# A change to a kernel

A Trainium2 kernel in Tile for eight cores. Each change is traced through the code before it is run; then its result is given, and at the end why.

## The inputs

From the reference program:

~~~python
kernel_name = 'mk_adaln_d1_jaxref_r8_d22552'
~~~

The reference program's inputs, by name, type and shape, before any split over the cores:

~~~text
L0_attn_hidden_states: bfloat16 [8, 256, 256]
L0_attn_Wq: bfloat16 [2048, 256]
L0_attn_bq: bfloat16 [2048]
L0_attn_Wk: bfloat16 [512, 256]
L0_attn_bk: bfloat16 [512]
L0_attn_Wv: bfloat16 [512, 256]
L0_attn_bv: bfloat16 [512]
L0_attn_Wo: bfloat16 [256, 2048]
L0_ffn_router_w: bfloat16 [16, 256]
L0_ffn_expert_bias: bfloat16 [16]
L0_ffn_gate_proj: bfloat16 [16, 256, 224]
L0_ffn_up_proj: bfloat16 [16, 256, 224]
L0_ffn_down_proj: bfloat16 [16, 224, 256]
L0_c: bfloat16 [8, 256]
L0_wmod: bfloat16 [256, 1536]
~~~

## The kernel

This version passes the check below.

~~~python
import concourse.bass as bass
import concourse.tile as tile
from concourse import mybir
from concourse.masks import make_identity
from concourse.replica_groups import get_cc_xor_peer_info
BF = mybir.dt.bfloat16
F32 = mybir.dt.float32
ALU = mybir.AluOpType
ACT = mybir.ActivationFunctionType
SH = ("core_a", "core_b", "hbm")
H, KVH, D, HID, S = 16, 4, 128, 256, 256
E, I = 16, 224
def input_shard_spec():
    return {
        "L0_attn_hidden_states": (SH, None, None),
        "L0_c": (SH, None),
    }
def kernel(tc, ins, outs):
    nc = tc.nc
    with tc.sbuf_pool(name="const", bufs=1) as cp, \
            tc.sbuf_pool(name="work", bufs=3) as wp, \
            tc.psum_pool(name="ps", bufs=2) as pp, \
            tc.manual_schedule():
        body(tc, nc, ins, outs, cp, wp, pp)
def body(tc, nc, ins, outs, cp, wp, pp):
    x_d = ins["L0_attn_hidden_states"]
    out_d = outs[0]
    def ps(tag, shape=(128, 512), dt=F32):
        return pp.tile(list(shape), dt, tag=tag, name="ps_" + tag, bufs=2)
    rot = [0]
    def nxt(shape=(128, 512), dt=F32):
        rot[0] += 1
        return ps("abr"[(rot[0] - 1) % 3], shape, dt)
    x_sb = cp.tile([128, 2, HID], BF, name="x_sb")
    nc.sync.dma_start(out=x_sb[:], in_=x_d[0].rearrange("(t p) h -> p t h", p=128))
    c_sb = cp.tile([2, 128], BF, name="c_sb")
    nc.scalar.dma_start(out=c_sb[:], in_=ins["L0_c"].rearrange("o (k p) -> (o k) p", p=128))
    wm1 = cp.tile([128, 2, 768], BF, name="wm1")
    wmod_r = ins["L0_wmod"].rearrange("(k p) m -> p k m", p=128)
    nc.sync.dma_start(out=wm1[:], in_=wmod_r[:, :, 0:768])
    fill = cp.tile([128, 512], BF, name="fill")
    nc.vector.memset(fill[:], 0.0)
    dmo = cp.tile([128, 1], F32, name="dmo")
    nc.scalar.activation(dmo[:], fill[:, 0:1], ACT.Exp)
    bias = cp.tile([128, 3072], BF, name="bias")
    nc.gpsimd.memset(bias[:, 0:1024], 0.0)
    nc.vector.memset(bias[:, 1024:3072], 0.0)
    for j, nm_ in enumerate(("L0_attn_bk", "L0_attn_bv", "L0_attn_bq")):
        w_ = (512, 512, 2048)[j]
        nc.scalar.dma_start(out=bias[0:1, 512 * j:512 * j + w_], in_=ins[nm_].rearrange("(o d) -> o d", o=1))
    wk = cp.tile([128, 2, 512], BF, name="wk")
    wv = cp.tile([128, 2, 512], BF, name="wv")
    wq = cp.tile([128, 2, 2048], BF, name="wq")
    wo = cp.tile([128, H, HID], BF, name="wo")
    wm2 = cp.tile([128, 2, 768], BF, name="wm2")
    gw = cp.tile([128, 2, E, I], BF, name="gw")
    uw = cp.tile([128, 2, E, I], BF, name="uw")
    dw = cp.tile([128, 28, HID], BF, name="dw")
    rw_r = cp.tile([16, HID], BF, name="rw_r")
    ebb = cp.tile([128, 16], BF, name="ebb")
    nc.sync.dma_start_transpose(out=wk[:], in_=ins["L0_attn_Wk"][:, :])
    nc.sync.dma_start_transpose(out=wv[:], in_=ins["L0_attn_Wv"][:, :])
    for i in range(2):
        nc.sync.dma_start_transpose(out=wq[:, :, 1024 * i:1024 * i + 1024],
                                    in_=ins["L0_attn_Wq"][1024 * i:1024 * i + 1024, :])
    for i in range(2):
        nc.sync.dma_start_transpose(out=wo[:, 8 * i:8 * i + 8, :],
                                    in_=ins["L0_attn_Wo"][:, 1024 * i:1024 * i + 1024])
    nc.sync.dma_start(out=wm2[:], in_=wmod_r[:, :, 768:1536])
    dflat = ins["L0_ffn_down_proj"].rearrange("e i h -> (e i) h").rearrange("(q m c) h -> q m c h", q=4, c=7)
    dw_v = dw[:].rearrange("p (q c) h -> p q c h", q=4)
    for a in range(2):
        for q in (2 * a, 2 * a + 1):
            es = slice(4 * q, 4 * q + 4)
            for w_, nm_ in ((gw, "L0_ffn_gate_proj"), (uw, "L0_ffn_up_proj")):
                src = ins[nm_].rearrange("e (p k) i -> k p e i", k=2)
                for k in range(2):
                    nc.sync.dma_start(out=w_[:, k, es, :], in_=src[k, :, es, :])
        for q in (2 * a, 2 * a + 1):
            nc.sync.dma_start(out=dw_v[:, q], in_=dflat[q])
    def chunks(w_, q, k):
        v_ = w_[:, k, 4 * q:4 * q + 4, :].rearrange("p e i -> p (e i)")
        return v_.rearrange("p (m c) -> p c m", c=7)
    ident = cp.tile([128, 128], BF, name="ident")
    make_identity(nc, ident[:])
    epst = cp.tile([128, 1], F32, name="epst")
    nc.gpsimd.memset(epst[:], 1e-5)
    mone = cp.tile([128, 2], F32, name="mone")
    nc.gpsimd.memset(mone[:], -1.0)
    mhalf = cp.tile([128, 2], F32, name="mhalf")
    nc.gpsimd.memset(mhalf[:], -0.5)
    ones = cp.tile([128, 256], BF, name="ones")
    nc.gpsimd.memset(ones[:], 1.0)
    def ln_rstd(mv, n):
        rs = wp.tile([128, n], F32, name=f"rs{n}")
        ve = wp.tile([128, n], F32, name=f"ve{n}")
        nc.gpsimd.tensor_scalar(ve[:], mv, 1e-5, None, op0=ALU.add)
        nc.gpsimd.tensor_tensor(rs[:], ve[:], mhalf[:, 0:n], ALU.pow)
        return rs
    def ln_xn(src, mean, rstd):
        xn = wp.tile([128, HID], BF, name="xn")
        nc.vector.tensor_scalar(xn[:], src, mean, rstd, op0=ALU.subtract, op1=ALU.mult)
        return xn
    def ln_T(xn, strided, tps):
        for k in range(2):
            v_ = xn[:].rearrange("p (m k) -> p k m", k=2)[:, k] if strided else xn[:, 128 * k:128 * k + 128]
            nc.tensor.transpose(tps[k][:], v_, ident[:])
    def ln_evac(tps, hT, t, mod):
        tok = slice(128 * t, 128 * t + 128)
        nc.vector.tensor_scalar(hT[0][:, tok], tps[0][:], mod[:, 2:3], mod[:, 0:1], op0=ALU.mult, op1=ALU.add)
        nc.scalar.activation(hT[1][:, tok], tps[1][:], ACT.Identity, bias=mod[:, 1:2], scale=mod[:, 3:4])
    def warm(n, w=512):
        w_ = ps("acc")
        for _ in range(n):
            nc.tensor.matmul(w_[:, 0:w], fill[:, 0:128], fill[:, 0:w], start=True, stop=True)
    warm(9, 256)
    cT = ps("r", (128, 2), BF)
    nc.tensor.transpose(cT[:], c_sb[:], ident[0:2, 0:2])
    warm(6, 256)
    st = wp.tile([128, 2, 6], F32, name="st")
    mvs, rss = [], []
    cm = wp.tile([128, 2], F32, name="cm")
    for t in range(2):
        mv = wp.tile([128, 2], F32, name="mv")
        nc.vector.bn_stats(st[:, t], x_sb[:, t, :])
        if t == 0:
            nc.vector.tensor_scalar(cm[:], cT[:], -80.0, None, op0=ALU.max)
        nc.vector.bn_aggr(mv[:], st[:, t])
        mvs.append(mv)
        rss.append(ln_rstd(mv[:, 1:2], 1))
    ec = wp.tile([128, 2], F32, name="ec")
    nc.scalar.activation(ec[:], cm[:], ACT.Exp, scale=-1.0)
    ec1 = wp.tile([128, 2], F32, name="ec1")
    nc.vector.tensor_scalar(ec1[:], ec[:], 1.0, None, op0=ALU.add)
    scu = cp.tile([128, 2], F32, name="scu")
    nc.vector.tensor_copy(scu[:], cT[:])
    rc = cp.tile([128, 2], F32, name="rc")
    nc.vector.reciprocal(rc[:], ec1[:])
    scT = cp.tile([128, 2, 1], BF, name="scT")
    nc.vector.tensor_tensor(scT[:, :, 0], scu[:], rc[:], ALU.mult)
    scL = cp.tile([128, 2, 1], BF, name="scL")
    def gate_cols(x_, n):
        s_ = wp.tile([128, n], F32, name=f"gs{n}")
        nc.gpsimd.tensor_scalar(s_[:], x_[:], 0.0, 2.0, op0=ALU.is_ge, op1=ALU.mult)
        nc.gpsimd.tensor_scalar(s_[:], s_[:], -1.0, None, op0=ALU.add)
        m_ = wp.tile([128, n], F32, name=f"gm{n}")
        nc.gpsimd.tensor_tensor(m_[:], x_[:], s_[:], ALU.mult)
        nc.gpsimd.tensor_scalar(m_[:], m_[:], 0.25, None, op0=ALU.max)
        g_ = wp.tile([128, n], F32, name=f"gc{n}")
        nc.gpsimd.tensor_tensor(g_[:], m_[:], s_[:], ALU.mult)
        return g_
    def split_cols(g_, n):
        gh = wp.tile([128, n, 1], BF, name=f"gh{n}")
        nc.gpsimd.tensor_copy(gh[:, :, 0], g_[:])
        gl = wp.tile([128, n, 1], BF, name=f"gl{n}")
        nc.gpsimd.tensor_tensor(gl[:, :, 0], g_[:], gh[:, :, 0], ALU.subtract)
        return gh, gl
    def gate_rows(gh, gl, n, tag, name):
        return gate_ev(gate_mm(gh, gl, n, ps(tag, (128, n, 128))), n, name)
    def gate_mm(gh, gl, n, gp):
        for j in range(n):
            nc.tensor.matmul(gp[:, j, :], gh[:, j].broadcast_to([128, 128]), ident[:], start=True, stop=False)
            nc.tensor.matmul(gp[:, j, :], gl[:, j].broadcast_to([128, 128]), ident[:], start=False, stop=True)
        return gp
    def gate_ev(gp, n, name):
        gg = cp.tile([128, n * 128], F32, name=name)
        nc.scalar.copy(gg[:], gp[:].rearrange("p j h -> p (j h)"))
        return gg
    def mod_mm(p, w, views, parts):
        for j, v_ in enumerate(views):
            todo = [(k, q) for k in range(2) for q in parts]
            for n, (k, q) in enumerate(todo):
                nc.tensor.matmul(p[:, j:j + 1], v_(w[:, k]), q[:, k], start=(n == 0), stop=(n == len(todo) - 1))
    def mod_evac(p, name):
        m = cp.tile([128, 4], F32, name=name)
        nc.vector.tensor_copy(m[:, 0:2], p[:, 0:2])
        nc.vector.tensor_scalar(m[:, 2:4], p[:, 2:4], 1.0, None, op0=ALU.add)
        return m
    pA = ps("r", (128, 4))
    mod_mm(pA, wm1, [lambda w, c0=c0: w[:, c0:c0 + 128] for c0 in (0, 128, 256, 384)], (scT,))
    warm(1, 128)
    hT = [cp.tile([128, S], BF, name=f"hT{k}") for k in range(2)]
    sk = cp.tile([128, 2, 512], BF, name="sk")
    v = cp.tile([128, 2, 512], BF, name="v")
    kps, vps = [], []
    def proj(t, tag, w_, b_, lst):
        p = ps(tag)
        for k in range(2):
            nc.tensor.matmul(p[:], hT[k][:, 128 * t:128 * t + 128], w_[:, k, :], start=(k == 0), stop=False)
        nc.tensor.matmul(p[:], ones[:, 0:128], b_, start=False, stop=True)
        lst.append(p)
    def k_mm(t):
        proj(t, "acc", wk, bias[:, 0:512], kps)
    def v_mm(t):
        proj(t, "b", wv, bias[:, 512:1024], vps)
    def kv_mm(t):
        k_mm(t)
        v_mm(t)
    def xn1(t):
        return ln_xn(x_sb[:, t, :], mvs[t][:, 0:1], rss[t][:])
    def xT(t, xn):
        tp = [ps(tag, (128, 128), BF) for tag in "ar"]
        ln_T(xn, False, tp)
        ln_evac(tp, hT, t, modA)
    xn = xn1(0)
    modA = mod_evac(pA, "modA")
    scf = wp.tile([128, 2], F32, name="scf")
    nc.vector.tensor_tensor(scf[:], scu[:], rc[:], ALU.mult)
    xT(0, xn)
    xn = xn1(1)
    nc.vector.tensor_tensor(scL[:, :, 0], scf[:], scT[:, :, 0], ALU.subtract)
    k_mm(0)
    xT(1, xn)
    pG = ps("r", (128, 2))
    mod_mm(pG, wm1, [lambda w, c0=c0: w[:, c0:c0 + 128] for c0 in (512, 640)], (scT, scL))
    v_mm(0)
    k_mm(1)
    v_mm(1)
    mk = wp.tile([128, 512], F32, name="mk")
    eks = [wp.tile([128, 512], BF, name=f"ek{t}") for t in range(2)]
    nc.vector.tensor_scalar(mk[:], kps[0][:], 0.0, None, op0=ALU.min)
    every = [cp.tile([128, 8, HID], BF, name=f"every{t}") for t in range(2)]
    nc.gpsimd.memset(every[0][:], 0.0)
    gax = wp.tile([128, 2], F32, name="gax")
    nc.vector.tensor_copy(gax[:], pG[:])
    gah, gal = split_cols(gate_cols(gax, 2), 2)
    nc.gpsimd.dma_start(out=rw_r[:], in_=ins["L0_ffn_router_w"][:, :])
    nc.gpsimd.dma_start(out=ebb[:], in_=ins["L0_ffn_expert_bias"][:].partition_broadcast(128))
    nc.scalar.activation(eks[0][:], mk[:], ACT.Exp)
    nc.vector.tensor_copy(v[:, 0, :], vps[0][:])
    rk = wp.tile([128, 512], F32, name="rk")
    nc.scalar.activation(rk[:], kps[1][:], ACT.Relu, scale=-1.0)
    nc.scalar.activation(eks[1][:], rk[:], ACT.Exp, scale=-1.0)
    def k_elu(t):
        nc.vector.scalar_tensor_tensor(sk[:, t, :], kps[t][:], 1.0, eks[t][:], op0=ALU.add, op1=ALU.max)
    k_elu(0)
    nc.vector.tensor_copy(v[:, 1, :], vps[1][:])
    sq = cp.tile([128, H, S], BF, name="sq")
    aT = cp.tile([128, H, S], BF, name="aT")
    mw = cp.tile([128, H, HID], BF, name="mw")
    wog = cp.tile([128, H, HID], BF, name="wog")
    xqs, yqs, eqs, nms, nes, rns, rbs, mps = {}, {}, {}, {}, {}, {}, {}, {}
    def q_mm(p):
        qp = ps("a", (128, 2, S))
        for i in range(2):
            cols = slice(128 * (2 * p + i), 128 * (2 * p + i) + 128)
            for k in range(2):
                nc.tensor.matmul(qp[:, i, :], wq[:, k, cols], hT[k][:], start=(k == 0), stop=False)
            nc.tensor.matmul(qp[:, i, :], bias[:, 1024 + cols.start:1024 + cols.stop], ones[:], start=False, stop=True)
        return qp
    def q_xq(p, qp, eng="act"):
        xq = wp.tile([128, 2, S], BF, name="xq", bufs=6)
        if eng == "dve":
            nc.vector.tensor_scalar(xq[:], qp[:], 1.0, None, op0=ALU.add)
        else:
            nc.scalar.activation(xq[:], qp[:], ACT.Copy, bias=1.0)
        xqs[p] = xq
    def q_yq(p):
        yq = wp.tile([128, 2, S], BF, name="yq", bufs=4)
        nc.vector.tensor_scalar(yq[:], xqs[p][:], -1.0, 0.0, op0=ALU.add, op1=ALU.min)
        yqs[p] = yq
    def q_exp(p):
        eq = wp.tile([128, 2, S], BF, name="eq", bufs=4)
        nc.scalar.activation(eq[:], yqs[p][:], ACT.Exp)
        eqs[p] = eq
    def q_max(p):
        nc.vector.tensor_tensor(sq[:, 2 * p:2 * p + 2, :], xqs[p][:], eqs[p][:], ALU.max)
    def a_nm(p):
        g = p // 2
        nm = ps("r", (128, 4))
        for i in range(2):
            for t in range(2):
                nc.tensor.matmul(nm[:, 2 * i + t:2 * i + t + 1], sq[:, 2 * p + i, 128 * t:128 * t + 128],
                                 ksum[:, g:g + 1], start=True, stop=True)
        nms[p] = nm
    def a_ne(p):
        ne = wp.tile([128, 4], F32, name="ne")
        nc.vector.tensor_scalar(ne[:], nms[p][:], 1e-6, None, op0=ALU.add)
        nes[p] = ne
    def a_rn(p):
        ne = nes[p]
        rn = wp.tile([128, 4, 1], BF, name="rn")
        with nc.allow_low_precision("bf16 operand of the broadcast matmul"):
            nc.vector.reciprocal(rn[:, :, 0], ne[:])
        rns[p] = rn
    def a_m(p):
        mp = ps("b")
        nc.tensor.matmul(mp[:], kvT[:, p // 2, :], wog[:, 2 * p:2 * p + 2, :].rearrange("p i h -> p (i h)"),
                         start=True, stop=True)
        mps[p] = mp
    def a_mev(p):
        nc.scalar.copy(mw[:, 2 * p:2 * p + 2, :].rearrange("p i h -> p (i h)"), mps[p][:])
    def wo_gate(p):
        nc.gpsimd.tensor_tensor(wog[:, 2 * p:2 * p + 2, :], wo[:, 2 * p:2 * p + 2, :],
                                gga[:].unsqueeze(1).broadcast_to([128, 2, HID]), ALU.mult)
    def a_rb(p):
        rb = ps("r" if p < 5 else "a", (128, 4, 128))
        for j in range(4):
            nc.tensor.matmul(rb[:, j, :], rns[p][:, j].broadcast_to([128, 128]), ident[:], start=True, stop=True)
        rbs[p] = rb
    def a_mul(p, t=None):
        tok = slice(0, S) if t is None else slice(128 * t, 128 * t + 128)
        nc.vector.tensor_tensor(aT[:, 2 * p:2 * p + 2, tok], sq[:, 2 * p:2 * p + 2, tok],
                                rbs[p][:].rearrange("p (i t) s -> p i (t s)", i=2)[:, :, tok], ALU.mult)
    def a_res(t):
        nc.tensor.matmul(acc[t][:], ident[:], x_sb[:, t, :], start=True, stop=False)
    acc = []
    def a_wo(p, t):
        for i in range(2):
            h = 2 * p + i
            nc.tensor.matmul(acc[t][:], aT[:, h, 128 * t:128 * t + 128], mw[:, h, :], start=False, stop=(h == H - 1))
    kvT = cp.tile([128, KVH, 128], BF, name="kvT")
    ksum = cp.tile([128, KVH], BF, name="ksum")
    q_xq(0, q_mm(0))
    qp1 = q_mm(1)
    gga = gate_rows(gah, gal, 2, "r", "gga")
    q_yq(0)
    k_elu(1)
    q_exp(0)
    q_xq(1, qp1)
    qp2 = q_mm(2)
    ksp = ps("r", (128, KVH))
    for g in range(KVH):
        for t in range(2):
            nc.tensor.matmul(ksp[:, g:g + 1], sk[:, t, 128 * g:128 * g + 128], ones[:, 0:1],
                             start=(t == 0), stop=(t == 1))
    kvp = ps("b", (128, KVH, 128))
    for g in range(KVH):
        gs_ = slice(128 * g, 128 * g + 128)
        for t in range(2):
            nc.tensor.matmul(kvp[:, g, :], v[:, t, gs_], sk[:, t, gs_], start=(t == 0), stop=(t == 1))
    nc.vector.tensor_copy(ksum[:], ksp[:])
    q_max(0)
    q_yq(1)
    q_xq(2, qp2)
    q_exp(1)
    q_yq(2)
    qps = {3: q_mm(3)}
    nc.gpsimd.memset(every[1][:], 0.0)
    for p in range(8):
        wo_gate(p)
    acc += [ps("acc", (128, HID)) for _ in range(2)]
    def mod_late():
        pB = ps("b", (128, 6))
        v2 = lambda c0, k: (lambda w: w[:, c0:c0 + 256].rearrange("p (m k) -> p k m", k=2)[:, k])
        mod_mm(pB[:, 0:4], wm2, [v2(0, 0), v2(0, 1), v2(256, 0), v2(256, 1)], (scT,))
        v1 = lambda c0: (lambda w: w[:, c0:c0 + 128])
        mod_mm(pB[:, 4:6], wm2, [v1(512), v1(640)], (scT, scL))
        gbx = wp.tile([128, 2], F32, name="gbx")
        nc.scalar.copy(gbx[:], pB[:, 4:6])
        modB = cp.tile([128, 4], F32, name="modB")
        nc.scalar.copy(modB[:, 0:2], pB[:, 0:2])
        nc.scalar.activation(modB[:, 2:4], pB[:, 2:4], ACT.Copy, bias=1.0)
        return modB, gbx
    def router_weights():
        rp = ps("b", (128, 2, 16), BF)
        for k in range(2):
            nc.tensor.transpose(rp[:, k, :], rw_r[:].rearrange("e (m k) -> e k m", k=2)[:, k], ident[0:16, 0:16])
        rw = cp.tile([128, 2, 16], BF, name="rw")
        nc.vector.tensor_copy(rw[:], rp[:])
        return rw
    def gate_b():
        nonlocal gbh, gbl
        gb4 = wp.tile([128, 4], F32, name="gb4")
        gbc = gate_cols(gbx, 2)
        nc.gpsimd.tensor_copy(gb4[:, 0:2], gbc[:])
        nc.gpsimd.tensor_tensor(gb4[:, 2:4], gbc[:], mone[:], ALU.pow)
        gbh, gbl = split_cols(gb4, 4)
    gbh = gbl = None
    m_at = {1: (0,), 2: (1,), 4: (2,), 5: (3, 4), 6: (5, 6), 7: (7,)}
    wo_at = {4: (0, 1), 5: (2,), 6: (3, 4), 7: (5,)}
    a_nm(0)
    for s in range(8):
        ms = list(m_at.get(s, ()))
        if s + 2 < 8:
            q_exp(s + 2)
        if s + 1 < 8:
            q_max(s + 1)
        a_ne(s)
        if s + 3 < 8:
            q_xq(s + 3, qps[s + 3])
        if s == 0:
            nc.scalar.copy(kvT[:], kvp[:])
        if s >= 5:
            a_rn(s)
        if s > 0:
            a_mul(s - 1)
        if s < 5:
            a_rn(s)
        if s + 3 < 8:
            q_yq(s + 3)
        if s + 4 < 8:
            qps[s + 4] = q_mm(s + 4)
        if s >= 5:
            a_m(ms[0])
            a_mev(ms[0])
            del ms[0]
        if s + 1 < 8:
            a_nm(s + 1)
        if s == 3:
            modB, gbx = mod_late()
            gate_b()
        if s >= 5:
            a_rb(s)
        for p in ms:
            a_m(p)
            a_mev(p)
        if s == 4:
            a_res(0)
            a_res(1)
        for p in wo_at.get(s, ()):
            a_wo(p, 0)
        if s < 5:
            a_rb(s)
        if s == 7:
            nc.scalar.activation(dmo[:], epst[:], ACT.Sqrt)
    for t in range(2):
        a_mul(7, t)
    rw = router_weights()
    a_wo(6, 0)
    a_wo(7, 0)
    for p in range(8):
        a_wo(p, 1)
    x1 = cp.tile([128, 2, HID], F32, name="x1")
    x1h = cp.tile([128, 2, HID], BF, name="x1h")
    x1l = cp.tile([128, 2, HID], BF, name="x1l")
    h2T = [cp.tile([128, S], BF, name=f"h2T{k}") for k in range(2)]
    wrt = [cp.tile([128, 16, 32], BF, name=f"wrt{t}") for t in range(2)]
    wb = [cp.tile([128, 4, 1, 128], BF, name=f"wb{t}") for t in range(2)]
    def ln2_bn(t):
        st2 = wp.tile([128, 6], F32, name="st2")
        nc.vector.bn_stats(st2[:], acc[t][:])
        return st2
    def ln2_aggr(st2):
        mv2 = wp.tile([128, 2], F32, name="mv2")
        nc.vector.bn_aggr(mv2[:], st2[:])
        return mv2
    def ln2_xn(t, mv2, rs):
        return ln_xn(acc[t][:], mv2[:, 0:1], rs[:])
    def keep_x1(t):
        nc.scalar.copy(x1[:, t, :], acc[t][:])
    def split_x1(t):
        xg = wp.tile([128, HID], F32, name="xg")
        nc.gpsimd.tensor_tensor(xg[:], x1[:, t, :], ggb[:, 256:512], ALU.mult)
        nc.gpsimd.tensor_copy(x1h[:, t, :], xg[:])
        nc.gpsimd.tensor_tensor(x1l[:, t, :], xg[:], x1h[:, t, :], ALU.subtract)
    def r_logits(t):
        lp = nxt((128, 16))
        for k in range(2):
            nc.tensor.matmul(lp[:], h2T[k][:, 128 * t:128 * t + 128], rw[:, k, :], start=(k == 0), stop=False)
        nc.tensor.matmul(lp[:], ident[:], ebb[:], start=False, stop=True)
        return lp
    def r_max(lp):
        mx = wp.tile([128, 8], F32, name="mx")
        nc.vector.max(mx[:], lp[:])
        nm_ = wp.tile([128, 1], F32, name="nmx")
        nc.vector.tensor_scalar(nm_[:], mx[:, 0:1], -0.5, None, op0=ALU.mult)
        top = wp.tile([128, 16], F32, name="top")
        nc.vector.tensor_scalar(top[:], lp[:], mx[:, 3:4], None, op0=ALU.is_ge)
        th = wp.tile([128, 16], F32, name="th")
        nc.scalar.activation(th[:], lp[:], ACT.Tanh, bias=nm_[:], scale=0.5)
        return top, th
    def r_w(t, top, th):
        dn = wp.tile([128, 16], F32, name="dn")
        nc.vector.tensor_scalar(dn[:], th[:], -1.0, 1.0, op0=ALU.mult, op1=ALU.add)
        up_ = wp.tile([128, 16], F32, name="up_")
        nc.vector.scalar_tensor_tensor(up_[:], th[:], 1.0, top[:], op0=ALU.add, op1=ALU.mult)
        rd = wp.tile([128, 16], F32, name="rd")
        nc.vector.reciprocal(rd[:], dn[:])
        yield
        em = wp.tile([128, 16, 1], F32, name="em")
        sm = wp.tile([128, 1], F32, name="sm")
        nc.vector.scalar_tensor_tensor(em[:, :, 0], up_[:], 1.0, rd[:], op0=ALU.mult, op1=ALU.mult, accum_out=sm[:])
        yield
        rsm = wp.tile([128, 1], F32, name="rsm")
        nc.vector.reciprocal(rsm[:], sm[:])
        yield
        nc.scalar.activation(wrt[t][:], em[:].broadcast_to([128, 16, 32]), ACT.Copy, scale=rsm[:])
        yield
    def r_wb(t):
        wbp = nxt((128, 4, 128))
        for q in range(4):
            nc.tensor.matmul(wbp[:, q, :], wrt[t][:, 4 * q:4 * q + 4, :].rearrange("p e r -> p (e r)"), ident[:],
                             start=True, stop=True)
        nc.scalar.copy(wb[t][:, :, 0, :], wbp[:])
    act = cp.tile([128, 2, 28, 128], BF, name="act")
    units = [(q, t, c0, min(c0 + 4, 7)) for a in range(2) for t in range(2) for q in (2 * a, 2 * a + 1) for c0 in (0, 4)]
    gus, pas = {}, {}
    def up(n):
        q, t, c0, c1 = units[n]
        g_ = nxt((128, 4, 128))
        u_ = nxt((128, 4, 128))
        for w_, p_ in ((gw, g_), (uw, u_)):
            for c in range(c0, c1):
                for k in range(2):
                    nc.tensor.matmul(p_[:, c - c0, :], chunks(w_, q, k)[:, c, :], h2T[k][:, 128 * t:128 * t + 128],
                                     start=(k == 0), stop=(k == 1))
        sg = wp.tile([128, 4, 128], BF, name="sg")
        nc.scalar.activation(sg[:, 0:c1 - c0, :], g_[:, 0:c1 - c0, :], ACT.Silu)
        gus[n] = (sg, u_)
    def pmul(n):
        q, t, c0, c1 = units[n]
        sg, u_ = gus[n]
        pa = wp.tile([128, 4, 128], BF, name="pa", bufs=5)
        nc.vector.tensor_tensor(pa[:, 0:c1 - c0, :], sg[:, 0:c1 - c0, :], u_[:, 0:c1 - c0, :], ALU.mult)
        pas[n] = pa
    def amul(n):
        q, t, c0, c1 = units[n]
        m = c1 - c0
        nc.vector.tensor_tensor(act[:, t, 7 * q + c0:7 * q + c1, :], pas[n][:, 0:m, :],
                                wb[t][:, q].broadcast_to([128, m, 128]), ALU.mult)
    oacc = [None, None]
    def down(n):
        q, t, c0, c1 = units[n]
        if oacc[t] is None:
            oacc[t] = ps("acc", (128, HID))
        if q == 2 and c0 == 0:
            for x_ in (x1h, x1l):
                nc.tensor.matmul(oacc[t][:], ident[:], x_[:, t, :], start=False, stop=False)
        for c in range(7 * q + c0, 7 * q + c1):
            nc.tensor.matmul(oacc[t][:], act[:, t, c, :], dw[:, c, :], start=(c == 0), stop=(c == 27))
    mine = [cp.tile([128, HID], BF, name=f"mine{t}") for t in range(2)]
    with tc.collective(replica_groups=[list(range(8))], shared_outs=[e_[:] for e_ in every], sems=2) as cc:
        def finish(t):
            nc.vector.tensor_tensor(mine[t][:], oacc[t][:], ggb[:, 0:256], ALU.mult)
            for arm in tc.SwitchCoreId([mybir.EngineType.Pool], n=128):
                first = arm.logical - arm.logical % 8
                to0 = [get_cc_xor_peer_info(first + r, r) for r in range(8)]
                r = arm.logical % 8
                cc.remote_dma(every[t][:, r, :], mine[t][:], remote_sem=cc.sems[t], pid=to0[r].peer_pid,
                              routing_id=to0[r].peer_routing_id, dma_engine_mask=to0[r].peer_dma_mask)
                if r == 0:
                    cc.wait_inc(cc.sems[t], sum(bin(i.peer_dma_mask).count("1") for i in to0), acquire=[every[t][:]])
            for q in range(2):
                (nc.scalar if q and t else nc.sync).dma_start(
                    out=out_d[4 * q:4 * q + 4, 128 * t:128 * t + 128, :].rearrange("r p h -> p r h"),
                    in_=every[t][:, 4 * q:4 * q + 4, :])
        mv0 = ln2_aggr(ln2_bn(0))
        sd0 = wp.tile([128, 1], F32, name="sd0")
        nc.scalar.activation(sd0[:], mv0[:, 1:2], ACT.Sqrt, bias=epst[:])
        nc.scalar.activation(dmo[:], fill[:, 0:1], ACT.Silu)
        rs0 = wp.tile([128, 1], F32, name="rs0")
        nc.vector.reciprocal(rs0[:], sd0[:])
        xn0 = ln2_xn(0, mv0, rs0)
        tp0 = [nxt((128, 128), BF) for _ in range(2)]
        ln_T(xn0, True, tp0)
        ggp = gate_mm(gbh, gbl, 4, nxt((128, 4, 128)))
        st2_1 = ln2_bn(1)
        ln_evac(tp0, h2T, 0, modB)
        ggb = gate_ev(ggp, 4, "ggb")
        mv1 = ln2_aggr(st2_1)
        rs1_ = ln_rstd(mv1[:, 1:2], 1)
        lp0 = r_logits(0)
        top0, th0 = r_max(lp0)
        up(0)
        keep_x1(0)
        xn1_ = ln2_xn(1, mv1, rs1_)
        rw0 = r_w(0, top0, th0)
        next(rw0)
        next(rw0)
        next(rw0)
        up(1)
        pmul(0)
        tp1 = [nxt((128, 128), BF) for _ in range(2)]
        ln_T(xn1_, True, tp1)
        next(rw0)
        ln_evac(tp1, h2T, 1, modB)
        pmul(1)
        up(2)
        r_wb(0)
        lp1 = r_logits(1)
        top1, th1 = r_max(lp1)
        keep_x1(1)
        pmul(2)
        up(3)
        amul(0)
        rw1 = r_w(1, top1, th1)
        next(rw1)
        up(4)
        split_x1(0)
        split_x1(1)
        amul(1)
        next(rw1)
        pmul(3)
        next(rw1)
        down(0)
        next(rw1)
        amul(2)
        down(1)
        pmul(4)
        up(5)
        r_wb(1)
        down(2)
        amul(3)
        down(3)
        amul(4)
        for n in range(6, 16):
            up(n)
            pmul(n - 1)
            amul(n - 1)
            if n < 14:
                down(n - 2)
            if n == 13:
                finish(0)
        pmul(15)
        amul(15)
        for n in range(12, 16):
            down(n)
        finish(1)
~~~

## The check

Each version is built for the chip and then run in the instruction-level simulator with its race detector on. The run must end, and the outputs must be finite and agree with the reference within bounds. A version can fail by a data race, a semaphore race, a deadlock, NaN or inf, wrong values, a read of memory that it has not written, or a refusal by the build. The simulator fills memory that was never written with NaN and refuses most reads of bytes that still belong to an earlier tile. Tile gives a tile its slot at its first write; tiles of one tag take their slots in the order in which the code first writes them, while other ready work may be reordered; a deadlock over slots is found when the kernel is built. The race detector takes semaphore waits and drains, with what follows from them, as order. Queue order serves between TensorE's matmuls and transposes, except in the row-tile case below; on another engine it does not order a compute instruction's write after an earlier compute instruction's read, whatever the distance. It also counts as data races, when nothing orders them, two engines on one PSUM bank and 32-partition quadrant, reads included; two matmuls from different row tiles of one tiling mode into one bank and quadrant; and two Pool instructions in which different Q7 cores both read or both write the same 16 partitions, the cores being counted from each operand's start partition. A wait on an engine's compute instruction covers its earlier compute instructions. Most reads of SBUF or PSUM bytes last written under another tensor's name are refused, padding included.

## Change 1, to the kernel above

~~~diff
--- before.py
+++ after.py
@@ -10,6 +10,7 @@
 SH = ("core_a", "core_b", "hbm")
 H, KVH, D, HID, S = 16, 4, 128, 256, 256
 E, I = 16, 224
+NB = 3
 def input_shard_spec():
     return {
         "L0_attn_hidden_states": (SH, None, None),
@@ -37,17 +38,16 @@
     nc.scalar.dma_start(out=c_sb[:], in_=ins["L0_c"].rearrange("o (k p) -> (o k) p", p=128))
     wm1 = cp.tile([128, 2, 768], BF, name="wm1")
     wmod_r = ins["L0_wmod"].rearrange("(k p) m -> p k m", p=128)
-    nc.sync.dma_start(out=wm1[:], in_=wmod_r[:, :, 0:768])
+    nc.sync.dma_start(out=wm1[:, :, 0:512], in_=wmod_r[:, :, 0:512])
+    bkv = cp.tile([1, 1024], BF, name="bkv")
+    for j, nm_ in enumerate(("L0_attn_bk", "L0_attn_bv")):
+        nc.scalar.dma_start(out=bkv[:, 512 * j:512 * j + 512], in_=ins[nm_].rearrange("(o d) -> o d", o=1))
     fill = cp.tile([128, 512], BF, name="fill")
     nc.vector.memset(fill[:], 0.0)
     dmo = cp.tile([128, 1], F32, name="dmo")
     nc.scalar.activation(dmo[:], fill[:, 0:1], ACT.Exp)
-    bias = cp.tile([128, 3072], BF, name="bias")
-    nc.gpsimd.memset(bias[:, 0:1024], 0.0)
-    nc.vector.memset(bias[:, 1024:3072], 0.0)
-    for j, nm_ in enumerate(("L0_attn_bk", "L0_attn_bv", "L0_attn_bq")):
-        w_ = (512, 512, 2048)[j]
-        nc.scalar.dma_start(out=bias[0:1, 512 * j:512 * j + w_], in_=ins[nm_].rearrange("(o d) -> o d", o=1))
+    bias = cp.tile([128, 2048], BF, name="bias")
+    nc.vector.memset(bias[:], 0.0)
     wk = cp.tile([128, 2, 512], BF, name="wk")
     wv = cp.tile([128, 2, 512], BF, name="wv")
     wq = cp.tile([128, 2, 2048], BF, name="wq")
@@ -59,10 +59,9 @@
     rw_r = cp.tile([16, HID], BF, name="rw_r")
     ebb = cp.tile([128, 16], BF, name="ebb")
     nc.sync.dma_start_transpose(out=wk[:], in_=ins["L0_attn_Wk"][:, :])
-    nc.sync.dma_start_transpose(out=wv[:], in_=ins["L0_attn_Wv"][:, :])
-    for i in range(2):
-        nc.sync.dma_start_transpose(out=wq[:, :, 1024 * i:1024 * i + 1024],
-                                    in_=ins["L0_attn_Wq"][1024 * i:1024 * i + 1024, :])
+    nc.sync.dma_start(out=wm1[:, :, 512:768], in_=wmod_r[:, :, 512:768])
+    for lo, hi in ((0, 512), (512, 1024), (1024, 2048)):
+        nc.sync.dma_start_transpose(out=wq[:, :, lo:hi], in_=ins["L0_attn_Wq"][lo:hi, :])
     for i in range(2):
         nc.sync.dma_start_transpose(out=wo[:, 8 * i:8 * i + 8, :],
                                     in_=ins["L0_attn_Wo"][:, 1024 * i:1024 * i + 1024])
@@ -120,24 +119,28 @@
     st = wp.tile([128, 2, 6], F32, name="st")
     mvs, rss = [], []
     cm = wp.tile([128, 2], F32, name="cm")
-    for t in range(2):
+    def ln1_aggr(t):
         mv = wp.tile([128, 2], F32, name="mv")
-        nc.vector.bn_stats(st[:, t], x_sb[:, t, :])
-        if t == 0:
-            nc.vector.tensor_scalar(cm[:], cT[:], -80.0, None, op0=ALU.max)
         nc.vector.bn_aggr(mv[:], st[:, t])
         mvs.append(mv)
         rss.append(ln_rstd(mv[:, 1:2], 1))
+    nc.vector.bn_stats(st[:, 0], x_sb[:, 0, :])
+    nc.vector.tensor_scalar(cm[:], cT[:], -80.0, None, op0=ALU.max)
+    ln1_aggr(0)
     ec = wp.tile([128, 2], F32, name="ec")
     nc.scalar.activation(ec[:], cm[:], ACT.Exp, scale=-1.0)
+    nc.scalar.dma_start_transpose(out=wv[:], in_=ins["L0_attn_Wv"][:, :])
+    nc.scalar.dma_start(out=bias[0:1, :], in_=ins["L0_attn_bq"].rearrange("(o d) -> o d", o=1))
+    scu = cp.tile([128, 2], F32, name="scu")
+    nc.vector.tensor_copy(scu[:], cT[:])
     ec1 = wp.tile([128, 2], F32, name="ec1")
     nc.vector.tensor_scalar(ec1[:], ec[:], 1.0, None, op0=ALU.add)
-    scu = cp.tile([128, 2], F32, name="scu")
-    nc.vector.tensor_copy(scu[:], cT[:])
     rc = cp.tile([128, 2], F32, name="rc")
     nc.vector.reciprocal(rc[:], ec1[:])
     scT = cp.tile([128, 2, 1], BF, name="scT")
     nc.vector.tensor_tensor(scT[:, :, 0], scu[:], rc[:], ALU.mult)
+    nc.vector.bn_stats(st[:, 1], x_sb[:, 1, :])
+    ln1_aggr(1)
     scL = cp.tile([128, 2, 1], BF, name="scL")
     def gate_cols(x_, n):
         s_ = wp.tile([128, n], F32, name=f"gs{n}")
@@ -180,61 +183,83 @@
     mod_mm(pA, wm1, [lambda w, c0=c0: w[:, c0:c0 + 128] for c0 in (0, 128, 256, 384)], (scT,))
     warm(1, 128)
     hT = [cp.tile([128, S], BF, name=f"hT{k}") for k in range(2)]
-    sk = cp.tile([128, 2, 512], BF, name="sk")
-    v = cp.tile([128, 2, 512], BF, name="v")
     kps, vps = [], []
-    def proj(t, tag, w_, b_, lst):
+    def proj(t, tag, w_, lst):
         p = ps(tag)
         for k in range(2):
-            nc.tensor.matmul(p[:], hT[k][:, 128 * t:128 * t + 128], w_[:, k, :], start=(k == 0), stop=False)
-        nc.tensor.matmul(p[:], ones[:, 0:128], b_, start=False, stop=True)
+            nc.tensor.matmul(p[:], hT[k][:, 128 * t:128 * t + 128], w_[:, k, :], start=(k == 0), stop=(k == 1))
         lst.append(p)
     def k_mm(t):
-        proj(t, "acc", wk, bias[:, 0:512], kps)
+        proj(t, "acc", wk, kps)
     def v_mm(t):
-        proj(t, "b", wv, bias[:, 512:1024], vps)
-    def kv_mm(t):
-        k_mm(t)
-        v_mm(t)
+        proj(t, "b", wv, vps)
+    def row_mm(j):
+        p = ps("b")
+        nc.tensor.matmul(p[:], ones[0:1, 0:128], bkv[:, 512 * j:512 * j + 512], start=True, stop=True)
+        return p
     def xn1(t):
         return ln_xn(x_sb[:, t, :], mvs[t][:, 0:1], rss[t][:])
     def xT(t, xn):
         tp = [ps(tag, (128, 128), BF) for tag in "ar"]
         ln_T(xn, False, tp)
         ln_evac(tp, hT, t, modA)
+    bk1 = cp.tile([128, 512], F32, name="bk1")
+    bvr = cp.tile([128, 512], BF, name="bvr")
+    bkp = row_mm(0)
+    bvp = row_mm(1)
+    nc.scalar.activation(bk1[:], bkp[:], ACT.Copy, bias=1.0)
     xn = xn1(0)
     modA = mod_evac(pA, "modA")
+    tps1 = [[ps(tag, (128, 128), BF) for tag in "ar"] for _ in range(2)]
+    ln_T(xn, False, tps1[0])
+    xn = xn1(1)
+    ln_evac(tps1[0], hT, 0, modA)
+    ln_T(xn, False, tps1[1])
+    ln_evac(tps1[1], hT, 1, modA)
     scf = wp.tile([128, 2], F32, name="scf")
     nc.vector.tensor_tensor(scf[:], scu[:], rc[:], ALU.mult)
-    xT(0, xn)
-    xn = xn1(1)
     nc.vector.tensor_tensor(scL[:, :, 0], scf[:], scT[:, :, 0], ALU.subtract)
+    nc.scalar.copy(bvr[:], bvp[:])
     k_mm(0)
-    xT(1, xn)
+    k_mm(1)
     pG = ps("r", (128, 2))
     mod_mm(pG, wm1, [lambda w, c0=c0: w[:, c0:c0 + 128] for c0 in (512, 640)], (scT, scL))
     v_mm(0)
-    k_mm(1)
+    bqp = ps("r", (128, 2 * NB))
+    for h in range(2 * NB):
+        nc.tensor.matmul(bqp[:, h:h + 1], bias[:, 128 * h:128 * h + 128], ones[:, 0:1], start=True, stop=True)
     v_mm(1)
-    mk = wp.tile([128, 512], F32, name="mk")
-    eks = [wp.tile([128, 512], BF, name=f"ek{t}") for t in range(2)]
-    nc.vector.tensor_scalar(mk[:], kps[0][:], 0.0, None, op0=ALU.min)
+    sk = cp.tile([128, 2, 512], BF, name="sk")
+    v = cp.tile([128, 2, 512], BF, name="v")
+    xks, eks = [], []
     every = [cp.tile([128, 8, HID], BF, name=f"every{t}") for t in range(2)]
-    nc.gpsimd.memset(every[0][:], 0.0)
+    nc.gpsimd.memset(every[0][:, :, 0:1], 0.0)
+    nc.gpsimd.memset(every[1][:, :, 0:1], 0.0)
+    def k_x(t):
+        xk = wp.tile([128, 512], BF, name="xk")
+        nc.vector.tensor_tensor(xk[:], kps[t][:], bk1[:], ALU.add)
+        yk = wp.tile([128, 512], BF, name="yk")
+        nc.vector.tensor_scalar(yk[:], xk[:], -1.0, 0.0, op0=ALU.add, op1=ALU.min)
+        ek = wp.tile([128, 512], BF, name="ek")
+        nc.scalar.activation(ek[:], yk[:], ACT.Exp)
+        xks.append(xk)
+        eks.append(ek)
+    def k_elu(t):
+        nc.vector.tensor_tensor(sk[:, t, :], xks[t][:], eks[t][:], ALU.max)
+    def v_ev(t):
+        nc.vector.tensor_tensor(v[:, t, :], vps[t][:], bvr[:], ALU.add)
+    k_x(0)
     gax = wp.tile([128, 2], F32, name="gax")
+    k_x(1)
     nc.vector.tensor_copy(gax[:], pG[:])
+    bq1 = cp.tile([128, 2 * NB], F32, name="bq1")
+    nc.vector.tensor_scalar(bq1[:], bqp[:], 1.0, None, op0=ALU.add)
     gah, gal = split_cols(gate_cols(gax, 2), 2)
     nc.gpsimd.dma_start(out=rw_r[:], in_=ins["L0_ffn_router_w"][:, :])
     nc.gpsimd.dma_start(out=ebb[:], in_=ins["L0_ffn_expert_bias"][:].partition_broadcast(128))
-    nc.scalar.activation(eks[0][:], mk[:], ACT.Exp)
-    nc.vector.tensor_copy(v[:, 0, :], vps[0][:])
-    rk = wp.tile([128, 512], F32, name="rk")
-    nc.scalar.activation(rk[:], kps[1][:], ACT.Relu, scale=-1.0)
-    nc.scalar.activation(eks[1][:], rk[:], ACT.Exp, scale=-1.0)
-    def k_elu(t):
-        nc.vector.scalar_tensor_tensor(sk[:, t, :], kps[t][:], 1.0, eks[t][:], op0=ALU.add, op1=ALU.max)
+    v_ev(0)
     k_elu(0)
-    nc.vector.tensor_copy(v[:, 1, :], vps[1][:])
+    k_elu(1)
     sq = cp.tile([128, H, S], BF, name="sq")
     aT = cp.tile([128, H, S], BF, name="aT")
     mw = cp.tile([128, H, HID], BF, name="mw")
@@ -245,13 +270,15 @@
         for i in range(2):
             cols = slice(128 * (2 * p + i), 128 * (2 * p + i) + 128)
             for k in range(2):
-                nc.tensor.matmul(qp[:, i, :], wq[:, k, cols], hT[k][:], start=(k == 0), stop=False)
-            nc.tensor.matmul(qp[:, i, :], bias[:, 1024 + cols.start:1024 + cols.stop], ones[:], start=False, stop=True)
+                nc.tensor.matmul(qp[:, i, :], wq[:, k, cols], hT[k][:], start=(k == 0), stop=(k == 1 and p < NB))
+            if p >= NB:
+                nc.tensor.matmul(qp[:, i, :], bias[:, cols], ones[:], start=False, stop=True)
         return qp
-    def q_xq(p, qp, eng="act"):
+    def q_xq(p, qp):
         xq = wp.tile([128, 2, S], BF, name="xq", bufs=6)
-        if eng == "dve":
-            nc.vector.tensor_scalar(xq[:], qp[:], 1.0, None, op0=ALU.add)
+        if p < NB:
+            for i in range(2):
+                nc.scalar.activation(xq[:, i], qp[:, i], ACT.Identity, bias=bq1[:, 2 * p + i:2 * p + i + 1])
         else:
             nc.scalar.activation(xq[:], qp[:], ACT.Copy, bias=1.0)
         xqs[p] = xq
@@ -313,30 +340,29 @@
     ksum = cp.tile([128, KVH], BF, name="ksum")
     q_xq(0, q_mm(0))
     qp1 = q_mm(1)
-    gga = gate_rows(gah, gal, 2, "r", "gga")
     q_yq(0)
-    k_elu(1)
     q_exp(0)
     q_xq(1, qp1)
-    qp2 = q_mm(2)
     ksp = ps("r", (128, KVH))
     for g in range(KVH):
         for t in range(2):
             nc.tensor.matmul(ksp[:, g:g + 1], sk[:, t, 128 * g:128 * g + 128], ones[:, 0:1],
                              start=(t == 0), stop=(t == 1))
+    gga = gate_rows(gah, gal, 2, "r", "gga")
+    qp2 = q_mm(2)
+    q_yq(1)
+    v_ev(1)
+    q_exp(1)
+    nc.vector.tensor_copy(ksum[:], ksp[:])
+    q_max(0)
+    q_xq(2, qp2)
     kvp = ps("b", (128, KVH, 128))
     for g in range(KVH):
         gs_ = slice(128 * g, 128 * g + 128)
         for t in range(2):
             nc.tensor.matmul(kvp[:, g, :], v[:, t, gs_], sk[:, t, gs_], start=(t == 0), stop=(t == 1))
-    nc.vector.tensor_copy(ksum[:], ksp[:])
-    q_max(0)
-    q_yq(1)
-    q_xq(2, qp2)
-    q_exp(1)
     q_yq(2)
     qps = {3: q_mm(3)}
-    nc.gpsimd.memset(every[1][:], 0.0)
     for p in range(8):
         wo_gate(p)
     acc += [ps("acc", (128, HID)) for _ in range(2)]
@@ -367,7 +393,7 @@
         nc.gpsimd.tensor_tensor(gb4[:, 2:4], gbc[:], mone[:], ALU.pow)
         gbh, gbl = split_cols(gb4, 4)
     gbh = gbl = None
-    m_at = {1: (0,), 2: (1,), 4: (2,), 5: (3, 4), 6: (5, 6), 7: (7,)}
+    m_at = {2: (0,), 3: (1,), 4: (2,), 5: (3, 4), 6: (5, 6), 7: (7,)}
     wo_at = {4: (0, 1), 5: (2,), 6: (3, 4), 7: (5,)}
     a_nm(0)
     for s in range(8):
~~~

### Trace

Step 1. Hunks in order.
- `NB = 3` is added.
- `wm1` loads in two DMAs (columns 0:512 and 512:768). A new `bkv` [1,1024] takes bk and bv. `bias` shrinks to [128,2048], memset on Vector only.
- The wv transpose leaves the sync queue. wq is split 512/512/1024.
- LN1 statistics are reordered on Vector. The wv transpose and the bq DMA go to the scalar queue after `ec`.
- `proj` loses its bias matmul. New: `row_mm` (tag b), `bk1`, `bvr`, `tps1` (tags a, r), `bqp` (tag r), `bq1`, `xk`/`yk`/`ek`. `every` is memset on column 0 of each row only.
- `q_mm` and `q_xq` split on `p < NB`.
- ksp, gga, qp2, v_ev(1) and kvp are reordered; `m_at` delays p = 0 and 1.

Step 2. Loads. Does every reader of `wm1` find its columns written? pA uses c0 = 0,128,256,384, ending at 512, the first DMA. pG uses 512 and 640, ending at 768, the second. wq ranges join as 0:512, 512:1024, 1024:2048, and each transpose of [n,256] yields [128,2,n], the shape already used for wk. All 2048 columns are covered.

Step 3. `bias[0:1, :]` receives bq after `nc.vector.memset(bias[:], 0.0)`. The overlap is a tracked write after write, so the DMA waits for the memset. For p=3 the bias columns are 768:896 and 896:1024; for p=7 the last is 1920:2048. The old base 1024 is gone from both tensor and index, so these agree.

Step 4. Two transposing streams: sync has wk, wq three times and wo twice; scalar now has `nc.scalar.dma_start_transpose(out=wv[:]...)`. The Trainium skill's DMA page warns that transposes in flight from two streams silently corrupt each other unless the later waits for the earlier's full count. Tile orders transposing streams itself, so wv is kept apart from the six sync transposes. No sync transpose is traced after wv, and the sync loads wait on no data from Scalar, so that ordering likely closes no cycle. The cost may be a stall on Scalar before bk1.

Step 5. Is `row_mm` legal? lhsT is `ones[0:1, 0:128]`, K=1, M=128; rhs is `bkv[:, 512*j:...]`, K=1, N=512, both bf16 from partition 0. The output is 512 fp32, one bank. `ones` is filled by Pool, and both halves of `bkv` by DMA. The matmul uses row tile 0 only, and bkp and bvp sit in the two separate b slots. The later full-row matmul into bkp's bank (vps0) waits on Scalar's read for bk1, which itself waited on the matmul; it does not lean on TensorE order.

Step 6. Slots, tag r: cT, pA, tps1[0][1], tps1[1][1], pG, bqp, ksp, gga, nm0.
- tps1[0][1] takes cT's slot after the `scu` copy; tps1[1][1] takes pA's after `mod_evac`.
- pG and bqp follow the two Scalar evacuations.
- ksp needs pG read: `gax` precedes `k_elu` on Vector.
- gga needs bqp read: `bq1` also precedes.
- nm0 needs `ksum`; nm1 needs the `gga` copy, before the loop on Scalar.
No release stands behind its own consumer.

Step 7. Tag a: two tps1 tiles, qp0, qp1, qp2 (after q_xq(0)), qp3 (after q_xq(1)). The four `ps` calls for tps1 come together, but slots are taken at the transposes, and all are evacuated before qp0.
Tag acc: three warm tiles, kps0, kps1, then acc0 and acc1. The kps tiles are read only by the `xk` adds, long before.

Step 8. Tag b: bkp, bvp, vps0, vps1, kvp, m0 (s=2), pB (s=3), m1 (s=3), m2. vps0 waits for bk1, vps1 for bvr; both stand on Scalar ahead of anything needing v. kvp waits for v_ev(0), m0 for v_ev(1), pB for the kvT copy at s=0, m1 for a_mev(0). At s=4, `wo_at` reads mw for 0 and 1, both evacuated by s=3. For s ≥ 5 `ms[0]` still exists. Could engine orders cross? TensorE: qp0, qp1, ksp, gga, qp2, kvp, qp3. Scalar: xq0, exp0, xq1, gga, exp1, xq2. Vector: yq0, yq1, v_ev1, ksum, max0, yq2. Each waits only on earlier-placed work; no cycle.

Step 9. K arithmetic. bk1 = b+1; xk = k+b+1; yk = min(xk−1, 0); sk = max(xk, exp(yk)). With k+b = 2: max(3,1) = 3. With −1: max(0, 0.37) = 0.37. That is elu+1, as before. xk is now bf16 before the exponent, the rounding the q path already carries. `tensor_tensor(xk, kps, bk1)` has one PSUM input, within the PSUM page's limit. For v, bvr holds bf16 biases unchanged, and the sum is rounded once to bf16.

Step 10. Q for p = 0,1,2: accumulation ends at k=1 (`stop=(k == 1 and p < NB)`). bqp column h is the sum over rows of bias[:,128h+m] times one, which is bq, since rows 1 to 127 are zero. Six single matmuls with start in one bank: a later start clears bits, not the other columns' data, and none accumulates again. bq1 adds 1, and Identity with column 2p+i gives q+b+1; the highest column is 5 of 6. For p=3 the bias matmul closes the group and Copy adds 1. These agree with the former formula.

Step 11. `every[t][:, :, 0:1]` leaves columns 1:256 of each row unset locally. Who writes them before the output DMA? Each core sends `every[t][:, r, :]` for r = 0..7, full 256 columns, so eight peers fill all eight rows. The wait sums all eight peers' increments with `acquire=[every[t][:]]` before the loads to `out_d`. The memset still gives the tile its slot, and `shared_outs` follows it. How the collective treats shared bytes at entry is not printed; no printed line reads them early.

Step 12. LN1: `st[:, 1]` is written just before `ln1_aggr(1)`, and appends keep the order 0, 1. `xn` is rebound only after ln_T of the first. `mhalf` precedes on Pool. scT is ready before scL's subtraction, and scL before pG.

Step 13. Space: work loses mk and rk (12 KiB) and ek0/ek1 (6 KiB), and gains xk, yk, ek (9 KiB). Const gains bkv, bk1, bvr (5 KiB) and loses 2 KiB. The net falls, so room is no concern.

Step 14. Weighing: no certain fault appears. The riskiest new access is the output read of the mostly unset `every`, closed by `cc.wait_inc(..., acquire=[every[t][:]])` after eight full-row writes. Next is the wv transpose on a second stream, closed by Tile's ordering. A small residue stays on k's extra rounding. The forecast is a pass.

Verdict before the run: it passes the check (chance of passing: 83 in 100).

### Result

The version read memory that it had not written, or went out of bounds.

~~~text
concourse.bass_interp.WorkerFailure: Worker process crashed during simulation: 3 (exit code 1)
Worker 3 raised RuntimeError: Attempt to read data for sbuf tensor every0_293 (id: 52) accessed memory that's partially uninitialized
~~~

## Trying a fix

Worker 3 read `every0` where bytes were never written; step 11 misread the senders. `to0[r]` is `get_cc_xor_peer_info(first + r, r)`: core first+r with xor distance r, whose peer is `first`. So arm r sends one row, `every[t][:, r, :]`, to the group's first core, and only the arm with r == 0 announces a count and acquires. Nothing arrives on the other seven, yet the `out_d` DMAs stand outside the arms and read all 256 columns of all rows on every core. Change 1's `memset(every[0][:, :, 0:1], 0.0)` leaves columns 1 to 255 unwritten there; the old full memset covered them. `every[1]` has the same slip and would fail in `finish(1)`. The repair must give every element a local value before the collective. Full memsets do that and leave the gather and its outputs unchanged.

~~~diff
--- before.py
+++ after.py
@@ -234,6 +234,6 @@
     xks, eks = [], []
     every = [cp.tile([128, 8, HID], BF, name=f"every{t}") for t in range(2)]
-    nc.gpsimd.memset(every[0][:, :, 0:1], 0.0)
-    nc.gpsimd.memset(every[1][:, :, 0:1], 0.0)
+    nc.gpsimd.memset(every[0][:], 0.0)
+    nc.gpsimd.memset(every[1][:], 0.0)
     def k_x(t):
         xk = wp.tile([128, 512], BF, name="xk")
~~~

Both tiles are now wholly zeroed on each core before the collective opens, so the seven non-receiving cores read zeros, as in the passing version, and the first core still waits for eight rows. Tile sizes and slots stay the same. The second full memset now precedes the gate columns on Pool, which only shifts order and adds no cycle. What remains is a fault hidden behind the crash: a late race, or the bf16 rounding of `xk`. Both look unlikely. Chance of passing: 88 in 100.

The patched version passed the check.

The run confirms that full local memsets remove the unset read and that the rest of change 1 passes with them; the patched version was not run on a chip. The patch cures the fault and gives up only the one-column memsets. "The repair must give every element a local value" is too wide: the first core's rows arrive from the senders. The `every[1]` memset could return to its old place, before the `wo_gate` loop.

## Why change 1 failed

An acquire covers only bytes that some sender delivers to the core that reads. A count declared under `if r == 0` is padded in the other arms at the join, so it brings them no row. The deciding lines are the `to0` list and that condition. Before the change, the two full zero memsets protected the stores on seven cores.

On a chip those cores would likely store leftover bytes where zeros were.

The trace in hindsight. Step 11 went wrong. It looked at the right buffer and asked the right question, then answered "Each core sends `every[t][:, r, :]` for r = 0..7" and "eight peers fill all eight rows". The arm sets `r = arm.logical % 8` and issues a single send; it is the comprehension building `to0` that runs over eight values. Running the arm for logical core 3 would have shown it: 3 XOR 3 is 0, so row 3 goes to core 0, and no arm addresses core 3.

The step also took `acquire=[every[t][:]]` as cover on every core. The name `to0`, the condition `if r == 0` and the full zero memsets that change 1 removed were all printed.

Step 14 repeated the error by naming that wait as what closes the riskiest access.

To carry over. When a change shrinks a memset of a remotely filled buffer, work out for each core which rows arrive there, evaluating the peer function in several arms. A gather to one core leaves the other cores' later reads dependent on the local memset.
